# A change to a kernel

A Trainium2 kernel in raw Bass. Each change is traced through the code before it is run; then its result is given, and at the end why.

## The inputs

The reference program's inputs, by name, type and shape:

~~~text
x: float32 [1250, 1024]
src: int32 [20000]
dst: int32 [20000]
L0_gnn_W: float32 [1024, 1024]
L0_gnn_a: float32 [1, 2048]
L0_mix_w_query_left: float32 [1024, 1024]
L0_mix_w_query_right: float32 [1024, 1024]
L0_mix_w_key: float32 [1024, 1024]
L0_mix_w_value: float32 [1024, 1024]
L0_ffn_gate_W: float32 [1024, 8]
L0_ffn_gate_b: float32 [8]
L0_ffn_expert_W: float32 [8, 1024, 1024]
L0_ffn_expert_b: float32 [8, 1024]
~~~

## The kernel

This version passes the check below. Parts that the changes do not touch are left out, as marked.

~~~python
from contextlib import ExitStack
import concourse.bass as bass
from concourse import mybir
def gps_layer(nc, x, src, dst, gnn_W, gnn_a, w_ql, w_qr, w_key, w_value, gate_W, gate_b, expert_W, expert_b, out):
    f32, f32r = mybir.dt.float32, mybir.dt.float32r
    f16, bf16 = mybir.dt.float16, mybir.dt.bfloat16
    i32, i16, u8 = mybir.dt.int32, mybir.dt.int16, mybir.dt.uint8
    ALU, ACT, AX = mybir.AluOpType, mybir.ActivationFunctionType, mybir.AxisListType
    P = 128
    N, D = x.shape
    E = src.shape[0]
    NE = expert_b.shape[0]
    NT = (N + P - 1) // P
    KB = D // P
    HALF = 512
    NH = D // HALF
    MB = HALF // P
    ROWS = [min(P, N - t * P) for t in range(NT)]
# ... lines 19 to 21 left out
    NB = 7
# ... lines 23 to 44 left out
    with ctx:
        def at(name, word, shape, dt=f32):
            return nc.alloc_sbuf_tensor_at(name, shape, dt, offset=base + 4 * word)
# ... lines 48 to 58 left out
        def sem(name):
            return ctx.enter_context(nc.semaphore(name))
        w_hi = [at(f"w_hi{s}", RING + 8192 * s, [P, KB, HALF], f32r) for s in range(2)]
        w_lo = [at(f"w_lo{s}", RING + 8192 * s + 4096, [P, KB, HALF], f32r) for s in range(2)]
        kv_in = [at(f"kv_in{s}", RING + 8192 * s + 4096, [P, KB, HALF]) for s in range(2)]
        w_raw = at("w_raw", RAW, [P, 2, 2, HALF])
        acc = at("acc", ACC, [P, NT, D])
        xn_hi = at("xn_hi", BIG, [P, NT, D], f32r)
        xn_lo = at("xn_lo", BIG + 10240, [P, NT, D], f32r)
        UPPER = [sum(KB - i for i in range(m)) * P for m in range(KB)]
        NUP = UPPER[-1] + P
        LOWER = {}
        for m in range(KB):
            for n in range(m + 1, KB):
                LOWER[(n, m)] = len(LOWER) * P
        NLOW = len(LOWER) * P
        gu_hi = at("gu_hi", ACC, [P, NUP], f32r)
        gu_lo = at("gu_lo", ACC + NUP, [P, NUP], f32r)
        gl_hi = at("gl_hi", BIG, [P, NLOW], f32r)
        gl_lo = at("gl_lo", BIG + NLOW, [P, NLOW], f32r)
        T0 = BIG + 2 * NLOW
        t_hi = at("t_hi", T0, [P, KB, HALF], f32r)
        t_lo = at("t_lo", T0 + 4096, [P, KB, HALF], f32r)
        kv_out = at("kv_out", T0 + 8192, [P, 4, HALF])
        xt_hi = at("xt_hi", BIG, [P, KB, N], f32r)
        xt_lo = at("xt_lo", BIG + KB * N, [P, KB, N], f32r)
        A = ACC
        q_hi = [at(f"q_hi{i}", A + 2048 * i, [P, KB, P], f32r) for i in range(3)]
        q_lo = [at(f"q_lo{i}", A + 2048 * i + 1024, [P, KB, P], f32r) for i in range(3)]
        q_in = [at(f"q_in{i}", A + 2048 * i + 1024, [P, KB, P]) for i in range(3)]
        X = A + 6144
        qs = at("qs", X, [P, 3, QW])
        HR = 6
# ... lines 92 to 98 stand in the diff
        hs = at("hs", X, [P, 4, HALF])
        tab_i = at("tab_i", X + 2048, [P, NC], i32)
        tab_t = at("tab_t", X + 2048 + NC, [P, NC], i32)
        a_bc = at("a_bc", QT, [P, 2 * D])
        a_junk = at("a_junk", QT + 2 * D, [P, HALF])
        h_hi = at("h_hi", BIG, [P, NT, D], f32r)
        h_lo = at("h_lo", BIG + 10240, [P, NT, D], f32r)
        h_in = at("h_in", BIG + 10240, [P, NT, D])
        TAIL = BIG + 2 * KB * N
        iota_g = at("iota_g", TAIL, [P, GS], f16)
        s_tab = at("s_tab", TAIL + GS // 2, [P, NC], f16)
        d_tab = at("d_tab", TAIL + GS // 2 + NC // 2, [P, NC], f16)
        off_i = at("off_i", TAIL + GS // 2 + NC, [P, P], i32)
        assert TAIL + GS // 2 + NC + P <= ACC and NC <= 2 * P
        run8 = at("run8", RING + 14336, [P, NBK, EC], u8)
        R1 = RING + 13312
        pos_i = at("pos_i", R1, [P, EC], i32)
        hi_i = at("hi_i", R1 + 480, [P, EC], i32)
        in8 = at("in8", QT, [P, NBK, EC], u8)
        HB = NT // 2
        place = at("place", QT + 2000, [P, HB, EC])
        bk_f = at("bk_f", QT + 2800, [P, EC], f16)
        tab_0 = at("tab_0", QT + 2000, [P, NC], i32)
        place_sum = at("place_sum", BIG + 17408, [P, HB, EC])
        pos_f = at("pos_f", BIG + 17408 + HB * EC, [P, EC])
        col_i = at("col_i", BIG + 17408 + HB * EC + EC, [P, EC], i32)
        assert 17408 + HB * EC + 2 * EC <= 20480
        tri = at("tri", RAW - 1024, [P, P])
        BS = 64
        assert NBK <= BS - NGR
        ends = at("ends", RAW - 896, [P, NGR, NT + 1])
        tot = at("tot", RAW - 832, [P, NBK])
        gb_i = at("gb_i", RAW - 768, [P, NBK], i32)
        gb_f = at("gb_f", RAW - 704, [P, NBK])
        gb_cum = at("gb_cum", RAW - 640, [P, NBK])
        place0 = at("place0", RAW - 576, [P, NBK])
        chunk_no = at("chunk_no", RAW - 512, [P, 2])
        off_f = at("off_f", RAW - 504, [P, 2])
        below = at("below", RAW - 448, [P, 2, NBK])
        assert NBK * EC <= 8000 and ACC + 2 * NUP <= RAW - 1024
        ATT_N = NT * P
        att_at = [(X + 1536, A + 4096, A + 4096 + ATT_N), (RING, RING + ATT_N, RING + 2 * ATT_N)]
        att = [at(f"att{i}", att_at[i][0], [P, NT, P]) for i in range(2)]
        att_hi = [at(f"att_hi{i}", att_at[i][1], [P, NT, P], f32r) for i in range(2)]
        att_lo = [at(f"att_lo{i}", att_at[i][2], [P, NT, P], f32r) for i in range(2)]
# ... lines 144 to 150 stand in the diff
        xg = at("xg", R2 + 9 * D, [P, 2, KB, P])
        R3 = R2 + 11 * D
        gw = at("gw", R3, [P, KB, NE])
        att_sum = at("att_sum", R3 + KB * NE, [P, 2, P])
        att_part = at("att_part", R3 + KB * NE + 2 * P, [P, NT // 2, P])
        assert NT == 10 and R3 + KB * NE + 2 * P + NT // 2 * P <= BIG
        e_hi = [at("e_hi0", BIG, [P, KB, D], f32r), at("e_hi1", RING, [P, KB, D], f32r)]
        e_lo = [at("e_lo0", BIG + KB * D, [P, KB, D], f32r), at("e_lo1", RING + KB * D, [P, KB, D], f32r)]
        e_raw = [at(f"e_raw{k}", BIG + 2 * KB * D + (k + MB) % KB * D, [P, D]) for k in range(KB)]
        assert BIG + 2 * KB * D + MB * D == A and MB * D == 4096
        EX = BIG + 3 * KB * D
        gx = at("gx", EX, [P, D])
        lt_hi = at("lt_hi", EX + D, [P, KB, P], f32r)
        lt_lo = at("lt_lo", EX + 2 * D, [P, KB, P], f32r)
        y = at("y", EX + 3 * D, [P, D])
        bias = at("bias", EX + 4 * D, [P, 2, D])
        assert EX + 6 * D <= RAW
        pad_r = at("pad_r", SMALL - HALF, [P, NE, P], f16)
        pad_c = at("pad_c", EX + 3 * D + HALF, [P, NE, NSLOT], f16)
        G = RAW
        def gate(name, shape, dt=f32):
            nonlocal G
# ... lines 173 to 179 left out
            assert G <= SMALL - HALF
# ... lines 181 to 215 left out
        yb = at("yb", YB, [P, D])
# ... lines 217 to 261 left out
        ps = ctx.enter_context(nc.psum_tensor("ps", [P, 8, HALF], f32))
        kv_d = nc.dram_tensor("kv_d", (D, D), f32).ap()
        mix_d = nc.dram_tensor("mix_d", (N, D), f32).ap()
        xn2_d = nc.dram_tensor("xn2_d", (N, D), f32).ap()
        h_d = nc.dram_tensor("h_d", (N, D), f32).ap()
        q_d = nc.dram_tensor("q_d", (D, N), f32).ap()
        al_d = nc.dram_tensor("al_d", (NT * P, 1), f32).ap()
        tab_d = nc.dram_tensor("tab_d", (P * NC, 1), i32).ap()
        def half(w, h):
            return w.rearrange("(k p) n -> p k n", p=P)[:, :, h * HALF:(h + 1) * HALF]
# ... lines 272 to 274 left out
        NQ = 2 * KB
# ... lines 276 to 279 left out
        def phase(name, owners):
            first[name] = len(owner)
            owner.extend(owners)
        G_PIECES = []
        for m in range(KB):
            lo, width = m * P, D - m * P
            cut = [width] if width <= HALF else [HALF, width - HALF]
            for w in cut:
                G_PIECES.append((m, lo, w))
                lo += w
        phase("G", ["dve"] * len(G_PIECES))
        LOW_KEYS = list(LOWER)
        LOW_BANKS = [LOW_KEYS[i:i + 4] for i in range(0, len(LOW_KEYS), 4)]
        phase("LOW", ["act", "dve"] * len(LOW_BANKS))
        phase("T0", ["dve"] * KB)
        phase("KV0", ["dve"] * KB)
        phase("T1", ["dve"] * KB)
        phase("KV1", ["dve"] * KB)
        XT_ORDER = [6, 7, 0, 1, 2, 3, 4, 5, 8, 9]
        XT_AHEAD = 5
        xt_of, h_of = {}, {}
        def xt_jobs(t):
            xt_of[t] = len(owner)
            owner.extend(["dve"] * 2)
        for t in XT_ORDER[:XT_AHEAD]:
            xt_jobs(t)
        for t in range(NT):
            h_of[t] = len(owner)
            owner.append("act")
            if XT_AHEAD + t < NT:
                xt_jobs(XT_ORDER[XT_AHEAD + t])
# ... lines 311 to 317 stand in the diff
            tr_job[t] = len(owner)
            owner.extend(["act"] * 2)
        for t in range(NT):
            if t == NT - 1:
                tr_jobs(NT - 3)
            gnn_job[t] = len(owner)
            owner.extend(["act", "dve", "act"] if t == NT - 1 else ["act", "act", "dve"])
            if 2 <= t < NT - 1:
                tr_jobs(t - 2)
        for t in range(NT - 2, NT):
            tr_jobs(t)
        def gnn_half(t, h):
            return gnn_job[t] + (2 * h if t == NT - 1 else h)
        def gnn_sum(t):
            return gnn_job[t] + (1 if t == NT - 1 else 2)
        def released(n):
            return (s_free_act if owner[n] == "act" else s_free_dve), owner[:n + 1].count(owner[n])
        def h_job(h, t):
            return h_of[t] if h == 0 else first["H1"] + t
        def q_job(i, c):
            return first["Q"] + 3 * i + c
        def mix_job(t, h):
            return first["MIX"] + NH * t + h
        s_x = [sem(f"s_xt{t}") for t in range(NT)]
        s_raw = [sem(f"s_raw{i}") for i in range(2)]
        s_const, s_edges, s_a, s_gw = (sem(n) for n in ("s_const", "s_edges", "s_a", "s_gw"))
        s_xn, s_xhi, s_xlo = sem("s_xn"), sem("s_xhi"), sem("s_xlo")
        s_whi, s_wlo = sem("s_whi"), sem("s_wlo")
        s_full, s_free_act, s_free_dve = sem("s_full"), sem("s_free_act"), sem("s_free_dve")
        s_hi = sem("s_hi")
# ... lines 348 to 353 stand in the diff
        s_qhi, s_qlo = sem("s_qhi"), sem("s_qlo")
        s_kvu = [sem(f"s_kvu{i}") for i in range(2 * UNITS)]
        s_kvhi, s_kvlo = sem("s_kvhi"), sem("s_kvlo")
        s_al, s_alsum, s_ald = sem("s_al"), sem("s_alsum"), sem("s_ald")
        s_alb = [sem(f"s_alb{i}") for i in range(2)]
        s_hhi, s_hlo = sem("s_hhi"), sem("s_hlo")
        s_bounds = sem("s_bounds")
        s_hot, s_counted, s_cadd, s_ig, s_cz = sem("s_hot"), sem("s_counted"), sem("s_cadd"), sem("s_ig"), sem("s_cz")
        s_tz0, s_tz, s_scat, s_tabr = sem("s_tz0"), sem("s_tz"), sem("s_scat"), sem("s_tabr")
        s_edge, s_in = sem("s_edge"), sem("s_in")
        s_off, s_offp, s_offi = sem("s_off"), sem("s_offp"), sem("s_offi")
        s_tri, s_tot, s_totp, s_pos = sem("s_tri"), sem("s_tot"), sem("s_totp"), sem("s_pos")
# ... lines 366 to 372 stand in the diff
        s_gate_used, s_gate, s_gexp = sem("s_gate_used"), sem("s_gate"), sem("s_gexp")
        s_tri2, s_gtot, s_gtotp, s_toks, s_tokp, s_route = (sem(n) for n in (
            "s_tri2", "s_gtot", "s_gtotp", "s_toks", "s_tokp", "s_route"))
        s_er = [sem(f"s_er{k}") for k in range(KB)]
        s_wtab, s_wsum, s_wslot = sem("s_wtab"), sem("s_wsum"), sem("s_wslot")
        s_bias = [sem(f"s_bias{i}") for i in range(2)]
        s_ehi, s_elo = sem("s_ehi"), sem("s_elo")
        s_gx, s_tok, s_tr, s_lhi, s_llo, s_mm, s_ye = (sem(n) for n in (
            "s_gx", "s_tok", "s_tr", "s_lhi", "s_llo", "s_mm", "s_ye"))
        s_passed = sem("s_passed")
        s_put, s_sum2, s_sc = sem("s_put"), sem("s_sum2"), [sem(f"s_sc{h}") for h in range(2)]
        s_gpos, s_non, s_nonp, s_pre, s_padt, s_pad, s_padp, s_rows, s_step = (sem(n) for n in (
            "s_gpos", "s_non", "s_nonp", "s_pre", "s_padt", "s_pad", "s_padp", "s_rows", "s_step"))
        s_chain = sem("s_chain")
        s_pool = sem("s_pool")
        block = ctx.enter_context(nc.Block())
        ring_free = {2: first["T0"] + KB, 3: first["KV0"] + 4, 4: first["KV0"] + KB, 5: first["T1"] + KB,
                     6: first["KV1"] + 4, 7: first["KV1"] + KB}
        GNN_END = gnn_job[NT - 1] + 3
        FIRST_LO = 3
        AHEAD = [4] + [5] * (NE - 2)
        MID = (P - 1) / 2
# ... lines 395 to 406 left out
        assert TICK_JOBS <= 3 * NQ + 2 * NH * 2
        @block.sync
        def _(sp):
            def load_unit(u):
                c, r = divmod(u, UNITS)
# ... lines 412 to 428 left out
            for h in range(NH):
                for m in range(KB):
                    if h == 1 and m == 0:
                        sp.wait_ge(s_full, first["T1"] + KB)
# ... lines 433 to 438 left out
                    sp.wait_ge(s_free_dve, released(first[f"KV{h}"] + m)[1])
                    sp.dma_start(kv_d[m * P:(m + 1) * P, h * HALF:(h + 1) * HALF], kv_out[:, m % 4]).then_inc(s_kvs[m % 4], 16)
# ... lines 441 to 451 left out
            sp.wait_ge(s_full, XT_LAST + 1)
            for i in range(3):
                load_q(i)
            for h in range(NH):
                for t in range(NT):
                    n, w = NT * h + t, ROWS[t]
                    sp.wait_ge(*released(h_job(h, t)))
                    sp.dma_start(h_d[t * P:t * P + w, h * HALF:(h + 1) * HALF], hs[0:w, n % 4, :]).then_inc(s_hst[n % 4], 16)
# ... lines 460 to 462 left out
            sp.dma_start(al_d.rearrange("(t p) o -> p (t o)", p=P), al[:, :], allow_slow_non_contiguous=True).then_inc(s_ald, 16)
            for s in s_kvs:
                sp.wait_ge(s, 16 * 2 * NH)
            def load_tile(t):
                i, w = NQ + t, ROWS[t]
                for c, (lo, n) in enumerate(QC):
                    if lo < t * P + w and t * P < lo + n:
                        sp.wait_ge(s_qs[c], 16 * KB)
                sp.dma_start(q_in[i % 3][:, :, 0:w], q_d.rearrange("(b p) n -> p b n", p=P)[:, :, t * P:t * P + w]).then_inc(s_q[i % 3], 16)
            for i in range(NQ):
                for c, (lo, w) in enumerate(QC):
                    if i % 2 == 1:
                        sp.wait_ge(*released(q_job(i, c)))
                        sp.dma_start(q_d[i // 2 * P:(i // 2 + 1) * P, lo:lo + w], qs[:, c, 0:w]).then_inc(s_qs[c], 16)
                    if i == NQ - 1 and c == 0:
                        load_tile(0)
                        load_tile(1)
                if i + 3 < NQ:
                    sp.wait_ge(s_full, q_job(i, 2) + 1)
                    load_q(i + 3)
                if i < 2 * UNITS:
# ... lines 484 to 491 stand in the diff
                if i == 0:
                    sp.wait_ge(s_ald, 16)
                sp.dma_start(al_bc[:, i, :], al_d[i * P:(i + 1) * P, :].rearrange("p o -> o p").partition_broadcast(P)).then_inc(s_alb[i], 16)
            for t in range(NT):
                if t == NT - 1:
                    sp.wait_ge(s_counted, NTK)
# ... lines 498 to 509 stand in the diff
                        sp.wait_ge(s_gx, first_block[running] * 16 + 32)
                    if e >= 1:
                        sp.wait_ge(s_elo, KB * (e - 1) + k + 1)
                    sp.dma_start(e_raw[k][:, :], expert_W[e, k * P:(k + 1) * P, :]).then_inc(s_er[k], 16)
            def load_bias(e):
                sp.dma_start(bias[:, e % 2, :], expert_b[e:e + 1, :].partition_broadcast(P)).then_inc(s_bias[e % 2], 16)
            def load_target(t):
                sp.wait_ge(s_z, t - 1)
                sp.dma_start(al_bc[:, t % 2, :], al_d[t * P:(t + 1) * P, :].rearrange("p o -> o p").partition_broadcast(P)).then_inc(s_alb[t % 2], 16)
            load_target(2)
            for t in range(NT + 1):
# ... lines 521 to 528 stand in the diff
                if t + 3 < NT:
                    load_target(t + 3)
                if t == 4:
                    sp.wait_ge(s_full, first["GNN"])
                    load_expert(0, range(MB))
                if t == NT:
                    sp.wait_ge(s_full, GNN_END)
                    load_expert(0, range(MB, KB))
                if t >= 1:
                    i = t - 1
                    sp.wait_ge(s_xn2, NT + i + 1)
                    sp.dma_start(xn2_d[i * P:i * P + ROWS[i], :], xn2[0:ROWS[i], i % 2, :]).then_inc(s_xn2d[i % 2], 16)
                    sp.dma_start(out[i * P:i * P + ROWS[i], :], x_in[0:ROWS[i], i % 2, :]).then_inc(s_x2s[i % 2], 16)
            load_bias(0)
            load_bias(1)
            load_expert(1, range(KB))
            sp.wait_ge(s_bounds, 1)
            first_block = [sp.value_load(bounds[0:1, e:e + 1], min_val=0, max_val=NBLK) for e in range(NE + 1)]
            for e in range(NE - 1):
                if e >= 1:
                    sp.wait_ge(s_ye, first_block[e] * 2 + 2)
                    load_bias(e + 1)
# ... lines 551 to 558 left out
        def _(pool):
# ... lines 560 to 574 left out
            pool.wait_ge(s_full, NB)
# ... lines 576 to 587 left out
                           allow_small_or_imprecise_dtypes=True).then_inc(s_ig, 1)
            def sum_tiles(t):
                pool.wait_ge(s_att, t + 1)
                if t >= 2:
                    pool.wait_ge(s_full, gnn_job[t - 2] + 3)
                if t == 0:
                    pool.wait_ge(s_full, first["GNN"])
                if t >= 1:
                    pool.wait_ge(s_sum, t)
                z, o, half_t = att[t % 2], att_sum[:, t % 2, :], NT // 2
                nc.gpsimd.tensor_tensor(att_part[:, :, :], z[:, 0:half_t, :], z[:, half_t:NT, :], ALU.add).then_inc(s_part, 1)
                pool.wait_ge(s_part, 3 * t + 1)
                nc.gpsimd.tensor_tensor(att_part[:, 0:2, :], att_part[:, 0:2, :], att_part[:, 2:4, :], ALU.add).then_inc(s_part, 1)
                pool.wait_ge(s_part, 3 * t + 2)
                nc.gpsimd.tensor_tensor(att_part[:, 0, :], att_part[:, 0, :], att_part[:, 1, :], ALU.add).then_inc(s_part, 1)
                pool.wait_ge(s_part, 3 * t + 3)
                nc.gpsimd.tensor_tensor(o, att_part[:, 0, :], att_part[:, 4, :], ALU.add).then_inc(s_sum, 1)
            sum_tiles(0)
            for t in range(NT + 2):
                if t >= 2:
                    pool.wait_ge(s_var, NT + t - 1)
# ... lines 609 to 619 stand in the diff
            nc.gpsimd.affine_select(out=tri2[:, :], in_=tri2[:, :], compare_op=ALU.is_ge, fill=1.0,
                                    base=0, pattern=[[-1, P]], channel_multiplier=1).then_inc(s_tri2, 1)
            nc.gpsimd.iota(tok[:, :], [[P, NT]], base=0, channel_multiplier=1,
                           allow_small_or_imprecise_dtypes=True).then_inc(s_tri2, 1)
            nc.gpsimd.iota(io16[:, :], [[1, P]], base=0, channel_multiplier=0,
                           allow_small_or_imprecise_dtypes=True).then_inc(s_tri2, 1)
            for i in range(2):
                pool.wait_ge(s_xn2d[i], 16 * (NT // 2))
                pool.wait_ge(s_x2s[i], 16 * (NT // 2))
            steps = [0]
            def step(i):
                steps[0] += 1
                i.then_inc(s_step, 1)
                pool.wait_ge(s_step, steps[0])
            G = nc.gpsimd
            pool.wait_ge(s_gpos, 1)
            step(G.tensor_scalar(last_p[:, :], g_cum[:, :], -1.0, float(P), ALU.add, ALU.mult))
            G.tensor_scalar(last_b[:, :], g_cum[:, :], -1.0, None, ALU.add)
            step(G.tensor_tensor(pad_n[:, :], g_pos[:, 0, :], last_p[:, :], ALU.subtract))
            step(G.tensor_scalar(pad_n[:, :], pad_n[:, :], -MID, -1.0, ALU.is_ge, ALU.mult))
            step(G.tensor_tensor(pad_n[:, :], pad_n[:, :], g_mask[:, 0, :], ALU.mult))
            G.tensor_scalar(pad_n[:, :], pad_n[:, :], 1.0, None, ALU.add).then_inc(s_non, 1)
# ... lines 642 to 665 left out
            with pool.Fori(0, blocks) as i:
# ... lines 667 to 671 left out
                for h in range(NH):
                    c = slice(h * HALF, (h + 1) * HALF)
# ... lines 674 to 686 left out
        def _(act):
            def split_hi(u):
                c, r = divmod(u, UNITS)
                act.wait_ge(s_raw[u % 2], 16 * (u // 2 + 1))
                if c >= 2 and r == 0 and c in ring_free:
                    act.wait_ge(s_full, ring_free[c])
                nc.scalar.copy(w_hi[c % 2][:, 2 * r:2 * r + 2, :], w_raw[:, u % 2]).then_inc(s_whi, 1)
            def evac(n, dst_ap, rows=P, cols=HALF):
                act.wait_ge(s_full, n + 1)
                i = nc.scalar.copy(dst_ap, ps[0:rows, n % NB, 0:cols])
                if owner[n] == "act":
                    i.then_inc(s_free_act, 1)
                else:
                    i.then_inc(s_hi, 1)
# ... lines 701 to 712 left out
            for i, (m, lo, w) in enumerate(G_PIECES):
                off = UPPER[m] + lo - m * P
                evac(first["G"] + i, gu_hi[:, off:off + w], cols=w)
                if i == NB - 1:
# ... lines 717 to 719 left out
            for i, keys in enumerate(LOW_BANKS):
                evac(first["LOW"] + 2 * i, gl_hi[:, LOWER[keys[0]]:LOWER[keys[0]] + len(keys) * P], cols=len(keys) * P)
            for h in range(NH):
                for m in range(KB):
                    if h == 1 and m == 0:
                        act.wait_ge(s_full, first["KV0"] + KB)
                    evac(first[f"T{h}"] + m, t_hi[:, m, :])
# ... lines 727 to 733 left out
            def xt_high(t):
                for g in range(2):
                    w = ROWS[t]
                    n = xt_of[t] + g
                    act.wait_ge(s_full, n + 1)
                    nc.scalar.copy(xt_hi[:, MB * g:MB * g + MB, t * P:t * P + w],
                                   ps[:, n % NB, :].rearrange("p (b c) -> p b c", c=P)[:, :, 0:w]).then_inc(s_hi, 1)
            for t in XT_ORDER[:XT_AHEAD]:
                xt_high(t)
            def q_hi_split(i):
                act.wait_ge(s_q[i % 3], 16 * (i // 3 + 1))
                w = P if i < NQ else ROWS[i - NQ]
                nc.scalar.copy(q_hi[i % 3][:, :, 0:w], q_in[i % 3][:, :, 0:w]).then_inc(s_qhi, 1)
            for h in range(NH):
                for t in range(NT):
# ... lines 749 to 752 left out
                    evac(h_job(h, t), hs[0:ROWS[t], n % 4, :], rows=ROWS[t])
# ... lines 754 to 763 left out
            for i in range(NQ):
                if 1 <= i and i + 2 < NQ:
                    q_hi_split(i + 2)
                if 1 <= i <= 2 * UNITS:
                    h, r = divmod(i - 1, UNITS)
                    act.wait_ge(s_kvu[i - 1], 16)
                    nc.scalar.copy(w_hi[h][:, 2 * r:2 * r + 2, :], kv_in[h][:, 2 * r:2 * r + 2, :]).then_inc(s_kvhi, 1)
                if i % 2 == 0:
                    for c, (lo, w) in enumerate(QC):
                        if i >= 2:
                            act.wait_ge(s_qs[c], 16 * (i // 2))
                        evac(q_job(i, c), qs[:, c, 0:w], cols=w)
            q_hi_split(NQ)
            def h_split(t):
                act.wait_ge(s_x[t], 48)
                nc.scalar.copy(h_hi[0:ROWS[t], t, :], h_in[0:ROWS[t], t, :]).then_inc(s_hhi, 1)
            for t in range(NT):
                if t + 1 < NT:
                    q_hi_split(NQ + t + 1)
                if t >= 1:
                    h_split(t - 1)
                if t == NT - 3:
                    act.wait_ge(s_z, 1)
                    nc.scalar.activation(att[0][:, :, :], att[0][:, :, :], ACT.Exp, scale=-1.0).then_inc(s_e, 1)
                if t == NT - 1:
                    act.wait_ge(s_full, mix_job(NT - 3, 1) + 1)
# ... lines 790 to 802 stand in the diff
                if i >= 1:
                    act.wait_ge(s_x2, i)
                for h in range(NH):
                    n = gnn_half(i, h)
                    act.wait_ge(s_full, n + 1)
                    c = slice(h * HALF, (h + 1) * HALF)
                    nc.scalar.activation(hneg[0:w, c], ps[0:w, n % NB, :], ACT.Exp, scale=rsum[0:w, i:i + 1])
                    nc.scalar.activation(hp[0:w, i % 2, c], ps[0:w, n % NB, :], ACT.Copy, bias=1.0,
                                         scale=rsum[0:w, i:i + 1]).then_inc(s_free_act, 1)
            def gate_in(i):
                w = ROWS[i]
                if i >= 2:
                    act.wait_ge(s_gate_used, i - 1)
                for g in range(2):
                    n = tr_job[i] + g
                    act.wait_ge(s_full, n + 1)
                    nc.scalar.copy(xg[:, i % 2, MB * g:MB * g + MB, 0:w],
                                   ps[:, n % NB, :].rearrange("p (b c) -> p b c", c=P)[:, :, 0:w]).then_inc(s_free_act, 1)
            for t in range(NT + 1):
                if 1 <= t < NT:
                    act.wait_ge(s_att, t + 1)
                    if t >= 2:
                        act.wait_ge(s_full, gnn_job[t - 2] + 3)
# ... lines 826 to 834 left out
            def expert_hi(e, rows):
                for k in rows:
# ... lines 837 to 844 left out
            act.wait_ge(s_full, GNN_END)
# ... lines 846 to 863 left out
            for e in range(NE):
# ... lines 865 to 868 left out
                with act.Fori(first_block[e], first_block[e + 1]) as i:
                    for h in range(NH):
                        c = slice(h * HALF, (h + 1) * HALF)
# ... lines 872 to 880 left out
        def _(dve):
# ... lines 882 to 886 left out
            def split_lo(u):
                c, r = divmod(u, UNITS)
# ... lines 889 to 892 left out
            def evac_lo(n, dst_ap, src_ap, hi_ap):
                hi_count[0] += 1
                dve.wait_ge(s_hi, hi_count[0])
                nc.vector.tensor_tensor(dst_ap, src_ap, hi_ap.bitcast(f32), ALU.subtract).then_inc(s_free_dve, 1)
            def norm_stats(t):
                w, v = ROWS[t], mvx[0:ROWS[t], t % 2, :]
                dve.wait_ge(s_x[t], 16)
                for g in range(2):
                    i = nc.vector.bn_stats(stats[0:w, g, :], acc[0:w, t, g * HALF:(g + 1) * HALF])
# ... lines 902 to 932 left out
            def gram_lo(i):
                m, lo, w = G_PIECES[i]
                off, n = UPPER[m] + lo - m * P, first["G"] + i
                evac_lo(n, gu_lo[:, off:off + w], ps[:, n % NB, 0:w], gu_hi[:, off:off + w])
# ... lines 937 to 946 left out
            for i in range(NB):
# ... lines 948 to 953 left out
            for i in range(NB, len(G_PIECES)):
                gram_lo(i)
                if NB + 1 <= i < NB + 1 + NGR - 3:
                    scan_group(i - NB + 2)
# ... lines 958 to 962 left out
            for i, keys in enumerate(LOW_BANKS):
                n, w = first["LOW"] + 2 * i + 1, len(keys) * P
                dve.wait_ge(s_full, n + 1)
                nc.vector.tensor_copy(gl_lo[:, LOWER[keys[0]]:LOWER[keys[0]] + w], ps[:, n % NB, 0:w]).then_inc(s_free_dve, 1)
            def bucket_places():
# ... lines 968 to 979 left out
                link(V.tensor_reduce(off_f[:, :], below[:, :, :], AX.X, ALU.add))
# ... lines 981 to 990 left out
            def edge_addresses():
# ... lines 992 to 995 left out
                link(V.tensor_reduce(pos_f[e_, :], place_sum[e_, :, :].rearrange("p a b -> p b a"), AX.X, ALU.add))
# ... lines 997 to 1001 left out
            for h in range(NH):
                for m in range(KB):
# ... lines 1004 to 1011 left out
                    evac_lo(n, t_lo[:, m, :], ps[:, n % NB, :], t_hi[:, m, :])
# ... lines 1013 to 1015 left out
                for m in range(KB):
# ... lines 1017 to 1026 left out
                    dve.wait_ge(s_full, n + 1)
# ... lines 1028 to 1030 left out
                    nc.vector.tensor_copy(kv_out[:, m % 4], ps[:, n % NB, :]).then_inc(s_free_dve, 1)
            def xt_low(t):
                for g in range(2):
# ... lines 1034 to 1038 left out
                    evac_lo(n, xt_lo[:, MB * g:MB * g + MB, t * P:t * P + w],
                            ps[:, n % NB, :].rearrange("p (b c) -> p b c", c=P)[:, :, 0:w],
# ... lines 1041 to 1045 left out
            def q_lo_split(i):
                dve.wait_ge(s_qhi, i + 1)
                w = P if i < NQ else ROWS[i - NQ]
# ... lines 1049 to 1053 left out
            for h in range(NH):
                for t in range(NT):
                    w, n = ROWS[t], NT * h + t
                    c = slice(h * HALF, (h + 1) * HALF)
# ... lines 1058 to 1060 left out
                    i = V.tensor_tensor_reduce(out=a_junk[0:w, :], in0=hs[0:w, n % 4, :], in1=a_bc[0:w, D + h * HALF:D + (h + 1) * HALF],
# ... lines 1062 to 1094 left out
            def add(b, j):
# ... lines 1096 to 1099 left out
                if q % REGS == 0:
                    r, c = divmod(q, P)
# ... lines 1102 to 1125 left out
            def q_product(j):
                i, c = divmod(j, 3)
                if i % 2 == 1:
                    n, w = q_job(i, c), QC[c][1]
                    dve.wait_ge(s_full, n + 1)
                    dve.wait_ge(s_free_act, released(q_job(i - 1, c))[1])
                    V.tensor_tensor(qs[:, c, 0:w], ps[:, n % NB, 0:w], qs[:, c, 0:w], ALU.mult).then_inc(s_free_dve, 1)
            for i in range(NQ):
                for c in range(3):
# ... lines 1135 to 1139 left out
                    if c == 1 and 1 <= i and i + 2 < NQ:
                        q_lo_split(i + 2)
                    if c == 2 and 1 <= i <= 2 * UNITS:
                        h, r = divmod(i - 1, UNITS)
# ... lines 1144 to 1146 left out
            q_lo_split(NQ)
            ticks_start(3 * NQ)
            q_product(3 * NQ - 1)
            def scores(t):
                z = att[t % 2][:, :, :]
                dve.wait_ge(s_alb[t % 2], 16 * (t // 2 + 1))
                if t == 1:
                    dve.wait_ge(s_full, first["GNN"])
                if t >= 2:
                    dve.wait_ge(s_atthi, t - 1)
                    dve.wait_ge(s_attlo, t - 1)
                    dve.wait_ge(s_sum, t - 1)
                link(nc.vector.tensor_tensor(z, al_bc[:, t % 2, :].unsqueeze(1).to_broadcast([P, NT, P]),
                                             ar[:, :].unsqueeze(2).to_broadcast([P, NT, P]), ALU.add))
                nc.vector.scalar_tensor_tensor(z, z, NEG_SLOPE, z, ALU.mult, ALU.max).then_inc(s_z, 1)
            def weights(t):
                w, z = ROWS[t], att[t % 2][:, :, :]
                dve.wait_ge(s_e, t + 1)
                if t == 0:
                    dve.wait_ge(s_cadd, NC)
                g, c = divmod(t * P, GS)
                nc.vector.scalar_tensor_tensor(z[:, :, 0:w], z[:, :, 0:w], F32_MAX, cnt[:, g, :, c:c + w],
                                               ALU.min, ALU.mult).then_inc(s_att, 1)
            def att_split(t):
                dve.wait_ge(s_atthi, t + 1)
                nc.vector.tensor_tensor(att_lo[t % 2][:, :, :], att[t % 2][:, :, :], att_hi[t % 2][:, :, :].bitcast(f32),
                                        ALU.subtract).then_inc(s_attlo, 1)
            def h_split(t):
# ... lines 1175 to 1185 stand in the diff
                if t >= 1:
                    h_split(t - 1)
                if t == NT - 4:
                    scores(0)
                if t == NT - 2:
                    weights(0)
# ... lines 1192 to 1197 stand in the diff
                if 2 <= t < NT + 2:
                    i = t - 2
                    w = ROWS[i]
                    n = gnn_sum(i)
                    dve.wait_ge(s_full, n + 1)
                    rs = rsum[0:w, i:i + 1]
                    nc.vector.tensor_scalar(rs, ps[0:w, n % NB, 0:1], GNN_EPS, None, ALU.add).then_inc(s_free_dve, 1)
                    dve.wait_ge(s_free_dve, released(n)[1])
                    nc.vector.reciprocal(rs, rs).then_inc(s_rsum, 1)
                if t + 1 < NT:
                    scores(t + 1)
                if 2 <= t < NT + 2:
                    pieces = [(NH - 1, slice(0, D))] if i < NT - 1 else [(h, slice(h * HALF, (h + 1) * HALF)) for h in range(NH)]
                    x2v = x_in[0:w, i % 2, :]
                    for h, c in pieces:
# ... lines 1213 to 1219 stand in the diff
                            nc.vector.bn_stats(stats[0:w, 0, :], x2v[:, c])
                        else:
                            last.then_inc(s_x2, 1)
                if t + 1 < NT:
                    weights(t + 1)
                if 2 <= t < NT + 2:
                    dve.wait_ge(s_x2, i + 1)
                    for g in range(0 if i < NT - 1 else 1, 2):
                        last = nc.vector.bn_stats(stats[0:w, g, :], x2v[:, g * HALF:(g + 1) * HALF])
                    link(last)
                    link(nc.vector.bn_aggr(mv[0:w, :], stats[0:w, :, :].rearrange("p a b -> p (a b)")))
                    nc.vector.tensor_scalar(mv[0:w, 1:2], mv[0:w, 1:2], LN_EPS, None, ALU.add).then_inc(s_var, 1)
                    dve.wait_ge(s_sd, NT + i + 1)
                    link(nc.vector.tensor_tensor(nt1[0:w, :], nt2[0:w, :], nt2[0:w, :], ALU.mult))
                    link(nc.vector.tensor_tensor(nt1[0:w, :], nt1[0:w, :], mv[0:w, 1:2], ALU.mult))
                    link(nc.vector.tensor_scalar(nt1[0:w, :], nt1[0:w, :], -0.5, 1.5, ALU.mult, ALU.add))
                    link(nc.vector.tensor_tensor(nt1[0:w, :], nt1[0:w, :], nt2[0:w, :], ALU.mult))
                    if i >= 2:
                        dve.wait_ge(s_full, tr_job[i - 2] + 2)
                        dve.wait_ge(s_xn2d[i % 2], 16 * (i // 2))
                    nc.vector.tensor_scalar(xn2[0:w, i % 2, :], x2v, mv[0:w, 0:1], nt1[0:w, :],
                                            ALU.subtract, ALU.mult).then_inc(s_xn2, 1)
            dve.wait_ge(s_tri2, 3)
            def expert_lo(e, rows):
                for k in rows:
# ... lines 1245 to 1268 left out
            link(V.tensor_reduce(g_m[:, :], S, AX.X, ALU.max))
            def choose(pick, scores, top):
                link(V.tensor_tensor(g_key[:, :, :], scores, over_experts(top), ALU.is_ge))
                link(V.tensor_tensor(g_key[:, :, :], g_key[:, :, :], over_tiles(rank[:, :]), ALU.mult))
                link(V.tensor_reduce(g_t[:, :], g_key[:, :, :], AX.X, ALU.max))
# ... lines 1274 to 1276 left out
            link(V.tensor_reduce(g_m2[:, :], g_s2[:, :, :], AX.X, ALU.max))
# ... lines 1278 to 1281 left out
            V.tensor_reduce(g_tot[:, :], g_in[:, :, :], AX.X, ALU.add).then_inc(s_gtot, 1)
# ... lines 1283 to 1299 left out
            link(V.tensor_reduce(p_f[:, :, :], g_prod[:, :, :, :], AX.X, ALU.add))
# ... lines 1301 to 1315 left out
            V.tensor_reduce(g_t[:, :], g_p[:, :, :], AX.X, ALU.add)
# ... lines 1317 to 1328 left out
            link(V.tensor_reduce(both, g_prod[:, :, :, :], AX.X, ALU.add))
# ... lines 1330 to 1352 left out
            V.tensor_reduce(w_slot[:, :], ps[:, 7, 0:3 * NSLOT].rearrange("p (j s) -> p s j", j=3), AX.X, ALU.add).then_inc(s_wslot, 1)
            first_block = [0]
            for e in range(NE):
# ... lines 1356 to 1359 left out
                with dve.Fori(first_block[e], first_block[e + 1]) as i:
                    for h in range(NH):
                        c = slice(h * HALF, (h + 1) * HALF)
# ... lines 1363 to 1369 left out
        def _(pe):
            def bank_free(n):
                if n >= NB:
                    pe.wait_ge(*released(n - NB))
# ... lines 1374 to 1379 left out
            def gram_piece(i, t):
# ... lines 1381 to 1384 left out
                last = three(ps[:, i % NB, 0:w], a, b, c, d, t, NT - 1)
                if t == NT - 1:
                    last.then_inc(s_full, 1)
            for t in range(NT):
                pe.wait_ge(s_xlo, t + 1)
                for i in range(NB):
                    gram_piece(i, t)
            for i in range(NB, len(G_PIECES)):
# ... lines 1393 to 1400 left out
            for i, keys in enumerate(LOW_BANKS):
                for part, (g, n) in enumerate(((gu_hi, first["LOW"] + 2 * i), (gu_lo, first["LOW"] + 2 * i + 1))):
                    bank_free(n)
                    if i == 0:
                        pe.wait_ge(s_free_dve, released(first["G"] + len(G_PIECES) - 1)[1])
                    if i == len(LOW_BANKS) - 1 and part == 0:
                        bucket_totals()
                    for j, (row, col) in enumerate(keys):
                        off = UPPER[col] + (row - col) * P
                        last = nc.tensor.transpose(ps[:, n % NB, j * P:(j + 1) * P], g[:, off:off + P].bitcast(f32), ident[:, :])
                    last.then_inc(s_full, 1)
# ... lines 1412 to 1420 left out
            for h in range(NH):
# ... lines 1422 to 1426 left out
                for m in range(KB):
                    n = first[f"T{h}"] + m
                    bank_free(n)
                    for k in range(KB):
                        last = three(ps[:, n % NB, :], gram(k, m, 0), gram(k, m, 1), w_hi[c % 2][:, k, :], w_lo[c % 2][:, k, :], k, KB - 1)
                    last.then_inc(s_full, 1)
                    if h == 0 and m == KB - 1:
                        bucket_offsets()
                for m in range(KB):
# ... lines 1436 to 1441 left out
                    for k in range(KB):
                        if m == 0:
                            pe.wait_ge(*released(first[f"T{h}"] + k))
                        last = three(ps[:, n % NB, :], w_hi[c % 2][:, k, col:col + P], w_lo[c % 2][:, k, col:col + P],
                                     t_hi[:, k, :], t_lo[:, k, :], k, KB - 1)
                    last.then_inc(s_full, 1)
            def transposes(n, tile, g, w):
                for b in range(MB):
                    last = nc.tensor.transpose(ps[:, n % NB, b * P:b * P + w], tile[0:w, (MB * g + b) * P:(MB * g + b + 1) * P],
                                               ident[0:w, 0:w])
                last.then_inc(s_full, 1)
# ... lines 1453 to 1458 left out
            def nodes_times(h, t):
# ... lines 1460 to 1463 left out
                for k in range(KB):
                    if t == 0 and k % 2 == 0:
                        pe.wait_ge(s_wlo, UNITS * c + k // 2 + 1)
                    last = three(ps[0:w, n % NB, :], xt_hi[:, k, t * P:t * P + w], xt_lo[:, k, t * P:t * P + w],
                                 w_hi[c % 2][:, k, :], w_lo[c % 2][:, k, :], k, KB - 1)
                last.then_inc(s_full, 1)
# ... lines 1470 to 1486 left out
            for i in range(NQ):
                pe.wait_ge(s_qlo, i + 1)
                for c, (lo, w) in enumerate(QC):
# ... lines 1490 to 1492 left out
                    for k in range(KB):
                        last = three(ps[:, n % NB, 0:w], q_hi[i % 3][:, k, :], q_lo[i % 3][:, k, :],
# ... lines 1495 to 1497 left out
                    last.then_inc(s_full, 1)
# ... lines 1499 to 1501 left out
            for t in range(NT):
                w, i = ROWS[t], NQ + t
                pe.wait_ge(s_qlo, i + 1)
                for h in range(NH):
                    n = mix_job(t, h)
                    bank_free(n)
                    now = tick_slots(3 * NQ + NH * t + h)
                    for k in range(KB):
                        last = three(ps[0:w, n % NB, :], q_hi[i % 3][:, k, 0:w], q_lo[i % 3][:, k, 0:w],
# ... lines 1511 to 1513 left out
                    last.then_inc(s_full, 1)
# ... lines 1515 to 1532 left out
            def nodes_half(t, h):
                w, n = ROWS[t], gnn_half(t, h)
                bank_free(n)
                for d in range(NT):
                    r = ROWS[d]
                    last = three(ps[0:w, n % NB, :], att_hi[t % 2][0:r, d, 0:w], att_lo[t % 2][0:r, d, 0:w],
                                 h_hi[0:r, d, h * HALF:(h + 1) * HALF], h_lo[0:r, d, h * HALF:(h + 1) * HALF], d, NT - 1)
                last.then_inc(s_full, 1)
            def weight_sums(t):
# ... lines 1542 to 1544 left out
                nc.tensor.matmul(ps[0:w, n % NB, 0:2], att_sum[:, t % 2, 0:w], ones[:, 0:2], start=True, stop=True).then_inc(s_full, 1)
# ... lines 1546 to 1598 left out
            for e in range(NE):
                with pe.Fori(first_block[e], first_block[e + 1]) as i:
                    for h in range(NH):
                        c = slice(h * HALF, (h + 1) * HALF)
# ... lines 1603 to 1633 left out
~~~

## The check

Each version is built for the chip and then run in the instruction-level simulator with its race detector on. The run must end, and the outputs must be finite and agree with the reference within bounds. A version can fail by a data race, a semaphore race, a deadlock, NaN or inf, wrong values, a read of memory that it has not written, or a refusal by the build. The simulator fills memory that was never written with NaN and refuses most reads of bytes that still belong to an earlier tile.

## Change 1, to the kernel above

~~~diff
--- before.py
+++ after.py
@@ -92,7 +92,7 @@
         HOT = X + 1664
         hot_s = at("hot_s", HOT, [P, HR, GS], f16)
         hot_d = at("hot_d", HOT + HR * GS // 2, [P, HR, P], f16)
-        ms = at("ms", X + HALF, [P, 2, HALF])
+        xm = at("xm", X + HALF, [P, 2, HALF])
         CNT = A + 8960
         cnt = at("cnt", CNT, [P, NGR, NT, GS], i16)
         assert X + 3 * QW <= HOT and X + 3 * HALF <= HOT and HOT + HR * GS // 2 + HR * P // 2 <= CNT and CNT + NBK * GS // 2 <= SMALL
@@ -144,7 +144,6 @@
         assert A + 4096 + 2 * ATT_N <= X + HALF and X + 1536 + ATT_N <= CNT
         R2 = RING + 3 * ATT_N
         hp = at("hp", R2, [P, 2, D])
-        mix_in = at("mix_in", R2 + 2 * D, [P, 2, D])
         x_in = at("x_in", R2 + 4 * D, [P, 2, D])
         hneg = at("hneg", R2 + 6 * D, [P, D])
         xn2 = at("xn2", R2 + 7 * D, [P, 2, D])
@@ -311,7 +310,7 @@
         XT_LAST = xt_of[XT_ORDER[-1]] + 1
         phase("H1", ["act"] * NT)
         phase("Q", (["act"] * 3 + ["dve"] * 3) * KB)
-        phase("MIX", ["act"] * (NH * NT))
+        phase("MIX", ["dve"] * (NH * NT))
         first["GNN"] = len(owner)
         gnn_job, tr_job = {}, {}
         def tr_jobs(t):
@@ -348,6 +347,7 @@
         s_kvs = [sem(f"s_kvs{i}") for i in range(4)]
         s_xn2 = sem("s_xn2")
         s_ms = [sem(f"s_ms{i}") for i in range(2)]
+        s_xr = [sem(f"s_xr{i}") for i in range(2)]
         s_hst = [sem(f"s_hst{i}") for i in range(4)]
         s_qs = [sem(f"s_qs{c}") for c in range(3)]
         s_q = [sem(f"s_q{i}") for i in range(3)]
@@ -366,7 +366,7 @@
         s_z, s_e, s_att, s_atthi, s_attlo = sem("s_z"), sem("s_e"), sem("s_att"), sem("s_atthi"), sem("s_attlo")
         s_mx = [sem(f"s_mx{i}") for i in range(2)]
         s_part, s_sum = sem("s_part"), sem("s_sum")
-        s_rsum, s_x2, s_xm = sem("s_rsum"), sem("s_x2"), sem("s_xm")
+        s_rsum, s_x2 = sem("s_rsum"), sem("s_x2")
         s_x2s = [sem(f"s_x2s{i}") for i in range(2)]
         s_var, s_sd = sem("s_var"), sem("s_sd")
         s_xn2d = [sem(f"s_xn2d{i}") for i in range(2)]
@@ -484,8 +484,17 @@
                     h, r = divmod(i, UNITS)
                     sp.wait_ge(s_full, h_job(h, NT - 1) + 1)
                     sp.dma_start(kv_in[h][:, 2 * r:2 * r + 2, :], half(kv_d, h)[:, 2 * r:2 * r + 2, :]).then_inc(s_kvu[i], 16)
+            def load_residual(j):
+                t, h = divmod(j, NH)
+                if j >= 2:
+                    sp.wait_ge(s_ms[j % 2], 16 * (j // 2))
+                sp.dma_start(xm[0:ROWS[t], j % 2, :], x[t * P:t * P + ROWS[t], h * HALF:(h + 1) * HALF]).then_inc(s_xr[j % 2], 16)
             sp.wait_ge(s_full, first["MIX"])
             load_tile(2)
+            for s in s_qs:
+                sp.wait_ge(s, 16 * KB)
+            for j in range(2):
+                load_residual(j)
             for s in s_hst:
                 sp.wait_ge(s, 16 * (NH * NT // 4))
             for i in range(2):
@@ -498,12 +507,15 @@
                 sp.dma_start(h_in[0:ROWS[t], t, :], h_d[t * P:t * P + ROWS[t], :]).then_inc(s_x[t], 16)
                 for h in range(NH):
                     sp.wait_ge(*released(mix_job(t, h)))
-                    sp.dma_start(mix_d[t * P:t * P + ROWS[t], h * HALF:(h + 1) * HALF], ms[0:ROWS[t], h, :]).then_inc(s_ms[h], 16)
+                    j = NH * t + h
+                    sp.dma_start(mix_d[t * P:t * P + ROWS[t], h * HALF:(h + 1) * HALF], xm[0:ROWS[t], j % 2, :]).then_inc(s_ms[j % 2], 16)
+                    if 1 <= j and j + 1 < NH * NT:
+                        load_residual(j + 1)
                 if t + 3 < NT:
                     sp.wait_ge(s_full, mix_job(t, 1) + 1)
                     load_tile(t + 3)
-            for s in s_ms:
-                sp.wait_ge(s, 16 * NT)
+            for b in range(2):
+                sp.wait_ge(s_ms[b], 16 * len(range(b, NH * NT, 2)))
             def load_expert(e, rows, running=None):
                 for k in rows:
                     if running is not None and k == AT_ONCE:
@@ -521,8 +533,7 @@
                 if t < NT:
                     if t >= 2:
                         sp.wait_ge(s_x2s[t % 2], 16 * (t // 2))
-                    sp.dma_start(mix_in[0:ROWS[t], t % 2, :], mix_d[t * P:t * P + ROWS[t], :]).then_inc(s_mx[t % 2], 16)
-                    sp.dma_start(x_in[0:ROWS[t], t % 2, :], x[t * P:t * P + ROWS[t], :]).then_inc(s_mx[t % 2], 16)
+                    sp.dma_start(x_in[0:ROWS[t], t % 2, :], mix_d[t * P:t * P + ROWS[t], :]).then_inc(s_mx[t % 2], 16)
                 if t == 0:
                     sp.dma_start(gw[:, :, :], gate_W.rearrange("(k p) e -> p k e", p=P)).then_inc(s_gw, 16)
                     sp.dma_start(gb[:, :], gate_b.rearrange("(o e) -> o e", o=1).partition_broadcast(P)).then_inc(s_gw, 16)
@@ -609,11 +620,6 @@
                     nc.gpsimd.tensor_tensor(nt2[:, :], mv[:, 1:2], hexp[:, :], ALU.pow).then_inc(s_sd, 1)
                 if t + 1 < NT:
                     sum_tiles(t + 1)
-                if 1 <= t <= NT:
-                    i = t - 1
-                    pool.wait_ge(s_mx[i % 2], 32 * (i // 2 + 1))
-                    v = x_in[0:ROWS[i], i % 2, :]
-                    nc.gpsimd.tensor_tensor(v, v, mix_in[0:ROWS[i], i % 2, :], ALU.add).then_inc(s_xm, 1)
             pool.wait_ge(s_att, NT)
             nc.gpsimd.memset(tri2[:, :], 0.0).then_inc(s_pool, 1)
             pool.wait_ge(s_pool, 4)
@@ -790,13 +796,6 @@
                     act.wait_ge(s_att, 1)
                     nc.scalar.copy(att_hi[0][:, :, :], att[0][:, :, :]).then_inc(s_atthi, 1)
                     h_split(t)
-                if t == 0:
-                    for s in s_qs:
-                        act.wait_ge(s, 16 * KB)
-                for h in range(NH):
-                    if t >= 1:
-                        act.wait_ge(s_ms[h], 16 * t)
-                    evac(mix_job(t, h), ms[0:ROWS[t], h, :], rows=ROWS[t])
             def nodes_out(i):
                 w = ROWS[i]
                 act.wait_ge(s_rsum, i + 1)
@@ -1175,11 +1174,19 @@
                 dve.wait_ge(s_hhi, t + 1)
                 nc.vector.tensor_tensor(h_lo[0:ROWS[t], t, :], h_in[0:ROWS[t], t, :], h_hi[0:ROWS[t], t, :].bitcast(f32),
                                         ALU.subtract).then_inc(s_hlo, 1)
+            def mix_add(j):
+                t, h = divmod(j, NH)
+                w, n = ROWS[t], mix_job(t, h)
+                dve.wait_ge(s_xr[j % 2], 16 * (j // 2 + 1))
+                dve.wait_ge(s_full, n + 1)
+                nc.vector.tensor_tensor(xm[0:w, j % 2, :], ps[0:w, n % NB, :], xm[0:w, j % 2, :], ALU.add).then_inc(s_free_dve, 1)
             for t in range(NT):
                 for h in range(NH):
                     j = 3 * NQ + NH * t + h
                     if j > 3 * NQ:
                         ticks_start(j)
+                    if j > 3 * NQ:
+                        mix_add(j - 3 * NQ - 1)
                     ticks_middle(j)
                     if h == 0 and t + 1 < NT:
                         q_lo_split(NQ + t + 1)
@@ -1192,6 +1199,7 @@
                 if t == NT - 1:
                     att_split(0)
                     h_split(t)
+                    mix_add(NH * NT - 1)
             for t in range(NT + 2):
                 if 1 <= t < NT:
                     att_split(t)
@@ -1213,7 +1221,7 @@
                         hv = hp[0:w, i % 2, c]
                         dve.wait_ge(s_free_act, released(gnn_half(i, h))[1])
                         link(nc.vector.scalar_tensor_tensor(hv, hneg[0:w, c], 1.0, hv, ALU.min, ALU.max))
-                        dve.wait_ge(s_xm, i + 1)
+                        dve.wait_ge(s_mx[i % 2], 16 * (i // 2 + 1))
                         last = nc.vector.scalar_tensor_tensor(x2v[:, c], hv, -1.0, x2v[:, c], ALU.add, ALU.add)
                         if h == 0:
                             link(last)
~~~

### Trace

1. Hunks in order.
- `ms` becomes `xm`, same place: X+512 to X+1536 words.
- `mix_in` is dropped.
- MIX jobs (20) change owner from act to dve, so they release on `s_free_dve`.
- `s_xr[0..1]` is added and `s_xm` removed.
- sp gains `load_residual` and a wait on `s_qs`.
- mix stores read `xm[j % 2]`, with `load_residual(j + 1)` after them; the closing `s_ms` wait is rewritten.
- `x_in` loads from `mix_d`, one DMA instead of two.
- Pool loses its add; act loses the MIX evacuation with its `s_qs` and `s_ms` waits.
- dve gains `mix_add`, called one job late plus once at the end; the x2 step waits on `s_mx` instead of `s_xm`.

2. Release counts. `released(n)` counts owners up to n, so dve must release in job order. dve runs `q_product(3 * NQ - 1)`, then `mix_add(0)` at j=49, ..., `mix_add(18)` at j=67, and `mix_add(NH * NT - 1)` = 19 at t=9. `gnn_sum(0)` comes later, in the GNN loop. All 20 occur once and in order. Act's count skips MIX and resumes with the GNN halves, whose waits also use `released`. Counts agree.

3. The `xm` ring. Loads 0 and 1 are issued before the loop.
- j=0: store 0 follows `released(mix_job(0,0))`; `1 <= j` is false.
- j=1: store 1, then load 2 waits `s_ms[0] >= 16`, meaning store 0 has landed.
- j=10: store 10, then load 11 waits `s_ms[1] >= 80`, stores 1,3,5,7,9.
- j=18: load 19 waits `s_ms[1] >= 144`, nine odd stores, through 17.
- j=19: no load.

`mix_add(j)` waits `s_xr[j % 2] >= 16*(j//2+1)`: 16 for j=0, 96 for 10, 160 for 19. Ten loads per parity supply 160. The closing wait asks 16*10, also exact.

4. Can two DMAs in flight share one of these semaphores? The Trainium skill's DMA page warns that a later transfer's increments can meet an earlier wait. Load j+2 is issued only after store j has completed, and store j follows `mix_add(j)`, which had consumed load j. Store j+2 follows load j+2, which follows completion of store j. Only one transfer per semaphore is ever in flight.

5. First write of `xm` against older data in X+512..X+1536. `qs` lies there. sp waits `s_qs` at 16*KB for all three chunks before `load_residual(0)`, so every store of `qs` has landed. Those stores followed the dve products, which followed act's evacuations.

`hs` also lies there, and the new load precedes the printed `for s in s_hst` wait. Is a store of `hs` slots 1 or 2 still reading? NT=10 gives N>1152, so three chunks need 3*QW above 1152: qs chunk 2 overlaps hs slot 2, and slot 1 is overlapped too. Act's qs writes therefore already had to follow those stores; the act lines 754 to 763 that would carry the wait are left out. Given that order, act evacuation, `s_free_act`, q_product, `s_free_dve`, the qs store and its `s_qs` carry it to the load. dve's own reads of `hs` precede q_product on its queue, whose release sp awaits. No new printed gap appears.

6. Act lost its `s_qs` wait. `att_lo[0]` spans A+5376 to A+6656 = X+512, over part of `qs`. Its writer is dve's `att_split(0)` at t=9, after `mix_add(0)` had waited `s_xr[0]`, issued after the `s_qs` waits. Covered. It ends exactly where `xm` begins, and `att[0]` begins at X+1536 where `xm` ends, so stores 18 and 19 still in flight overlap neither.

7. Act also lost its `s_full` waits on MIX. `q_hi_split(NQ+t+1)` overwrites the slot of three tiles before; its input load is issued after `sp.wait_ge(s_full, mix_job(t, 1) + 1)`, and for tile 2 after first["MIX"]. For tiles 0 and 1, sp has waited `released(q_job(15,0))`, so PE has finished Q iterations 13 and 14. `h_hi` lands over `xt_hi`, and `s_x[t] >= 48` comes from a load issued after all Q jobs. `att_hi[0]` keeps its wait on `mix_job(NT - 3, 1) + 1`; the last slot-2 tile is i=23, t=7, exactly that job. `att_hi[1]` in the weight ring follows `s_att` 2, and `scores(1)` waits first["GNN"]. Each place has its own order.

8. Deadlock. dve at t=0, h=1 runs `mix_add(0)`: PE job 0 needs of dve only work issued before, such as `q_lo_split(NQ)` and ticks. Middle, t=5, h=0: `mix_add(9)` needs load 9, issued after store 8; `mix_add(8)` ran at t=4, h=1. The following `q_lo_split(NQ+6)` needs load_tile(6), issued after sp iteration 3, which needs `mix_add(7)`, run at t=4, h=0.

End: sp at t=9 waits `s_counted`; `TICK_JOBS <= 3 * NQ + 2 * NH * 2` puts the ticks within job 56, far earlier than j=66. `h_in[9]` follows store 17, from `mix_add(17)` at j=66+... more exactly j = 48+18 = 66; `mix_add(18)` is at j=67.

9. That fixes step 2 too: `mix_add(18)` is at j=67, as written there. `mix_add(19)` needs load 19, issued after store 18. dve's preceding `att_split(0)` needs act's `s_atthi`, which needs `weights(0)` at t=8, `s_e` at act t=7 and `scores(0)` at dve t=6. `h_split(9)` needs `h_in[9]`, needing no add after `mix_add(17)`. PE's job 19 needs the bank of mix job 12. No cycle.

10. Does any GNN consumer start on a MIX bank early? GNN job k reuses the bank of mix job 13+k, with `bank_free` now waiting for dve. `mix_add` reads n%7, while ticks use another bank; PE waits before reuse.

11. `x_in` path. Its DMA overlies the weight ring; sp has by then waited `released(mix_job(9,1))`, and all `s_ms`, so PE is done and `mix_d` has landed. One load per slot gives 16 each; dve waits 16 for i=0,1, 32 for i=2,3, 80 for i=8,9. Load t=2 waits `s_x2s[0] >= 16`, after dve's wait for load 0. `mix_d` holds mix+x once, and Pool's second add is gone, so the sum is x + mix + hp - 1, as before.

12. Operands: `mix_add` takes one PSUM and one SBUF input, fp32, SBUF out, legal for VectorE. Rows for t=9 are `ROWS[t]` in load, add and store. Two semaphores in, one out.

13. No fault found. The riskiest access is the first residual DMA into X+512..X+1536, closed by `sp.wait_ge(s, 16 * KB)` over `s_qs` and the qs chain; the hs part rests on act lines left out. Forecast: the version passes.

Verdict before the run: it passes the check (chance of passing: 88 in 100).

### Result

The version passed the check. It also gave the right result on a Trainium2 chip.

## Why change 1 passed

A near version failed with a data race:

~~~text
RaceCondition: Single-core race (core 0)
WRITE(att_lo0_118) without proper synchronization with prior op WRITE(xm_80) which is DVE instruction #1085, but this WRITE is only synchronized with DVE instructions through #1083.
Prior Instruction I-6277 : DVE TensorTensor wait:S[s_full]>=165 out=[dt.float32@xm_80_set:[[1536, 98], [1, 512]]] in=[dt.float32@ps_set+1536:[[4096, 98], [1, 512]], dt.float32@xm_80_set:[[1536, 98], [1, 512]]] op=AluOpType.add  update:S[s_free_dve]++1
[cut]
~~~

From that version to this one (the hunks that bear on the fault; 2 others are left out):

~~~diff
--- before.py
+++ after.py
@@ -93,5 +93,5 @@
         hot_s = at("hot_s", HOT, [P, HR, GS], f16)
         hot_d = at("hot_d", HOT + HR * GS // 2, [P, HR, P], f16)
-        xm = at("xm", X, [P, 3, HALF])
+        xm = at("xm", X + HALF, [P, 2, HALF])
         CNT = A + 8960
         cnt = at("cnt", CNT, [P, NGR, NT, GS], i16)
@@ -509,12 +509,12 @@
                     sp.wait_ge(*released(mix_job(t, h)))
                     j = NH * t + h
-                    sp.dma_start(mix_d[t * P:t * P + ROWS[t], h * HALF:(h + 1) * HALF], xm[0:ROWS[t], j % 3, :]).then_inc(s_ms[j % 3], 16)
-                    if 1 <= j and j + 2 < NH * NT:
-                        load_residual(j + 2)
+                    sp.dma_start(mix_d[t * P:t * P + ROWS[t], h * HALF:(h + 1) * HALF], xm[0:ROWS[t], j % 2, :]).then_inc(s_ms[j % 2], 16)
+                    if 1 <= j and j + 1 < NH * NT:
+                        load_residual(j + 1)
                 if t + 3 < NT:
                     sp.wait_ge(s_full, mix_job(t, 1) + 1)
                     load_tile(t + 3)
-            for b in range(3):
-                sp.wait_ge(s_ms[b], 16 * len(range(b, NH * NT, 3)))
+            for b in range(2):
+                sp.wait_ge(s_ms[b], 16 * len(range(b, NH * NT, 2)))
             def load_expert(e, rows, running=None):
                 for k in rows:
@@ -1178,7 +1178,7 @@
                 t, h = divmod(j, NH)
                 w, n = ROWS[t], mix_job(t, h)
-                dve.wait_ge(s_xr[j % 3], 16 * (j // 3 + 1))
+                dve.wait_ge(s_xr[j % 2], 16 * (j // 2 + 1))
                 dve.wait_ge(s_full, n + 1)
-                nc.vector.tensor_tensor(xm[0:w, j % 3, :], ps[0:w, n % NB, :], xm[0:w, j % 3, :], ALU.add).then_inc(s_free_dve, 1)
+                nc.vector.tensor_tensor(xm[0:w, j % 2, :], ps[0:w, n % NB, :], xm[0:w, j % 2, :], ALU.add).then_inc(s_free_dve, 1)
             for t in range(NT):
                 for h in range(NH):
~~~

The easiest place to break is the join between `xm` and `att_lo[0]`. With `ATT_N` = 1280, `att_lo[0]` runs from A+5376 to A+6656, which is X+512. Here `xm` starts at `X + HALF`, exactly there, and ends at X+1536, where `att[0]` begins. The lines that keep it right are `xm = at("xm", X + HALF, [P, 2, HALF])` and `assert A + 4096 + 2 * ATT_N <= X + HALF and X + 1536 + ATT_N <= CNT`.

The near version put `xm` at X with three slots, so slot 0, X to X+512, lay under the last 512 words of `att_lo[0]`. The message's add writes 98 rows at offset 0 of `xm` and reads PSUM at +1536, bank 3. It waits for `s_full` 165, job 164, and 164 % 7 = 3. This is likely `mix_add(18)`, since 18 % 3 = 0. At t = 9 `att_split(0)` comes after it and waits on `s_atthi`, not on that add. The checker found order only through DVE #1083, not #1085.

The rule is the message's: two DVE writes to the same bytes need synchronization even on one queue. The Vector page measures only the same-engine read-after-write. The store of job 18 would also have been reading slot 0 with nothing printed that holds `att_split(0)` for it (not run).

The trace in hindsight. Step 6 decided it: it placed the end of `att_lo[0]` at X+512, the start of `xm`, and named stores 18 and 19 as possibly still in flight. It did not name the unsynchronized DVE write that the near version's message reports, but disjoint addresses close that too. Recounted: 80 and 144 for loads 11 and 19, `mix_add(18)` at j = 67, `mix_add(17)` at j = 66, job 23 in slot 2, GNN job k on the bank of mix job 13+k. 

Step 5 rested on left-out act lines for the `hs` order, and step 10 on left-out lines for the tick bank. The result leaves neither with a reported fault in the simulator; the chip result shows right values in its run.

To carry over. When a change places a buffer over a region that later tensors reuse, compute both end addresses in words. For any slot that overlaps, find what orders its last write, last reads and last store before the new writer, a wait or, on one engine, an explicit drain, even when both writers are on VectorE.
